# A change to a kernel

A Trainium2 kernel in raw Bass. Each change is traced through the code before it is run; then its result is given, and at the end why.

## The inputs

The reference program's inputs, by name, type and shape:

~~~text
x: float32 [16, 128, 128]
ctx_1024: float32 [16, 128, 128]
L0_attn_Wq_w: float32 [128, 128]
L0_attn_Wq_b: float32 [128]
L0_attn_Wk_w: float32 [128, 128]
L0_attn_Wk_b: float32 [128]
L0_attn_Wv_w: float32 [128, 128]
L0_attn_Wv_b: float32 [128]
L0_attn_convq_w: float32 [128, 128, 3]
L0_attn_convq_b: float32 [128]
L0_attn_convk_w: float32 [128, 128, 3]
L0_attn_convk_b: float32 [128]
L0_attn_qproj_w: float32 [128, 256]
L0_attn_qproj_b: float32 [128]
L0_attn_kproj_w: float32 [128, 256]
L0_attn_kproj_b: float32 [128]
L0_attn_tau1_w: float32 [256, 1, 3]
L0_attn_tau1_b: float32 [256]
L0_attn_tau2_w: float32 [16, 256, 1]
L0_attn_tau2_b: float32 [16]
L0_attn_del1_w: float32 [256, 1, 3]
L0_attn_del1_b: float32 [256]
L0_attn_del2_w: float32 [16, 256, 1]
L0_attn_del2_b: float32 [16]
L0_attn_out_w: float32 [128, 128]
L0_attn_out_b: float32 [128]
L0_xattn_w_igate: float32 [4, 384]
L0_xattn_b_igate: float32 [4]
L0_xattn_w_fgate: float32 [4, 384]
L0_xattn_b_fgate: float32 [4]
L0_xattn_ln_weight: float32 [128]
L0_ffn_weight: float32 [128, 128]
L0_ffn_bias: float32 [128]
~~~

## The kernel

This version passes the check below. Parts that the changes do not touch are left out, as marked.

~~~python
from contextlib import ExitStack
import concourse.bass as bass
from concourse import mybir
ALU = mybir.AluOpType
ACT = mybir.ActivationFunctionType
F32 = mybir.dt.float32
BF16 = mybir.dt.bfloat16
FP8 = mybir.dt.float8e4
AX_X = mybir.AxisListType.X
P = 128
B = 16
S = 128
D = 128
H = 16
DK = D // H
NH = 4
DH = D // NH
TAPS = 3
QB = 32
FP6_MAX = 7.5
FP8_STEP = 64.0
LN_EPS = 1e-5
CB = 4
NC = B // CB
CT = CB * S
G = 4
HG = H // G
PAIRS = B // 2
VP = 40
VB = H * VP
RING = 3
CW = DH + 1
GC = 2 * NH + NH
STEP = 8
CELL = 5
MASKED = -1e30
TURN = dict(mt=0, A=0, max=0, split=2, pv=2, pad=5, B=4, exp=4, dec=0, qk=2, c=2, keys=6)
AT = dict(att=27, y1=28, r1=29, x1=29, x1T=33, x1Te=33, gates=35, gab=35, l1=35, lf=35, F=37, g=37,
          gT=38, scan=38, spread=38, mask=42, nGT=40, d=41, em=41, hst=52, hn=52, hq=54, vs=54, rh=54, t=56, z2=56, bn2=57, r2=57,
          quant=58, x2b=58, xdT=61, xdTe=62, ffn=62, r3=63, out=64)
LAST = 2 * STEP * (PAIRS - 1) + max(AT.values())
def decoder_kernel(nc, x, ctx, Wq_w, Wq_b, Wk_w, Wk_b, Wv_w, Wv_b, convq_w, convq_b, convk_w, convk_b,
                   qproj_w, qproj_b, kproj_w, kproj_b, tau1_w, tau1_b, tau2_w, tau2_b, del1_w, del1_b,
                   del2_w, del2_b, out_w, out_b, w_igate, b_igate, w_fgate, b_fgate, ln_weight,
                   ffn_w, ffn_b, out):
    with ExitStack() as stack:
        def sb(name, shape, dt=F32):
            return stack.enter_context(nc.sbuf_tensor(name, shape, dt))
        def sem(name):
            return stack.enter_context(nc.semaphore(name))
        ps = [stack.enter_context(nc.psum_tensor(f"bank{i}", [P, 512], F32)) for i in range(8)]
# ... lines 52 to 76 left out
        xt = sb("xt", [P, B, D]); cin = sb("cin", [P, B, D])
        xTp = sb("xTp", [P, B, S + 2]); xTb = sb("xTb", [P, B, S])
        cT = sb("cT", [P, B, S]); ct = sb("ct", [P, B, NH, CW])
        gc = sb("gc", [P, B, 2 * NH]); cm = sb("cm", [P, B, NH])
        K = sb("K", [P, B, S]); Qm = sb("Qm", [P, HG, B, S])
        va = sb("va", [P, B, D]); ed = sb("ed", [P, B, H])
        u = sb("u", [P, 2, 2, 2, CT]); qf = sb("qf", [P, CB, S]); q2 = sb("q2", [P, CB, S]); th = sb("th", [P, CB, S])
        nm = sb("nm", [P, 2, H]); nr = sb("nr", [P, H]); nmt = sb("nmt", [P, 2, P], BF16); nmT = sb("nmT", [P, 2, P], BF16)
        prob = u[:, 1].rearrange("p n j (i s) -> p (n j) i s", i=HG)
        vp = sb("vp", [P, RING, VB]); ep = sb("ep", [P, RING, VB])
        rden = sb("rden", [P, 2, S]); attT = sb("attT", [P, 2, S])
        sq = sb("sq", [P, D]); ss1 = sb("ss1", [P, 2]); ln1 = sb("ln1", [P, 2]); rs1 = sb("rs1", [P, 2])
        x1 = sb("x1", [P, 3, 2, D]); x1T = sb("x1T", [P, 2, 2, S])
        gb = sb("gb", [P, 2, 2, 2 * NH]); gab = sb("gab", [P, 2, NH]); gl = sb("gl", [P, 2, NH]); lf = sb("lf", [P, 2, NH])
        fs = sb("fs", [P, 2, NH]); g = sb("g", [P, 2, 2, NH]); ng = sb("ng", [P, 2, NH])
        nG = sb("nG", [2 * NH, 2, S]); dd = sb("dd", [P, 2 * NH]); em = sb("em", [P, 2 * NH])
        cTm = sb("cTm", [P, 2, NH, S])
        gsum = sb("gsum", [P, 2, 2 * NH, S]); dec = sb("dec", [P, 2, NH, S]); cc = sb("cc", [P, 2, NH, S])
        n8 = sb("n8", [P, 8, 2 * NH]); hq = sb("hq", [P, 2 * NH, DH]); hw = sb("hw", [P, 2 * NH, DH])
        z2 = sb("z2", [P, 2, D]); st = sb("st", [P, 2, 6]); mv = sb("mv", [P, 2, 2]); ln2 = sb("ln2", [P, 2]); rs2 = sb("rs2", [P, 2])
        x2 = sb("x2", [P, 2, D]); x2b = sb("x2b", [P, 2, D])
        qs8 = sb("qs8", [P, 3, 2 * D // QB]); x8 = sb("x8", [P, 2, D], FP8); xd = sb("xd", [P, 2, D]); xdT = sb("xdT", [P, 2, S])
        ss3 = sb("ss3", [P, 2]); ln3 = sb("ln3", [P, 2]); rs3 = sb("rs3", [P, 2]); yo = sb("yo", [P, 2, 2, D])
        scr = [nc.dram_tensor(f"gate_sums_{i}", [2 * NH, S], F32).ap() for i in range(2)]
# ... lines 101 to 109 left out
        k_ps = sem("k_ps"); k_sb = sem("k_sb"); q_ps = sem("q_ps"); qf_sb = sem("qf_sb"); v_ps = sem("v_ps"); v_sb = sem("v_sb")
        tau_ps = sem("tau_ps"); th_sb = sem("th_sb"); del_ps = sem("del_ps"); dl_sb = sem("dl_sb"); dt_ps = sem("dt_ps"); ed_sb = sem("ed_sb")
        q2_sb = sem("q2_sb"); qm_sb = sem("qm_sb"); xb_sb = sem("xb_sb"); ct_sb = sem("ct_sb"); fb_sb = sem("fb_sb")
        a_ready = sem("a_ready"); maxed = sem("maxed"); msplit = sem("msplit"); mt_ps = sem("mt_ps"); mt_sb = sem("mt_sb")
        b_ready = sem("b_ready"); exps = sem("exps"); va_done = sem("va_done"); pv_done = sem("pv_done")
        att_done = sem("att_done"); y1_ps = sem("y1_ps"); r1_done = sem("r1_done"); x1_done = sem("x1_done")
        x1T_ps = sem("x1T_ps"); x1T_sb = sem("x1T_sb"); gates_ps = sem("gates_ps"); gab_done = sem("gab_done"); l1_done = sem("l1_done")
        lf_done = sem("lf_done"); F_ps = sem("F_ps"); g_done = sem("g_done"); gT_ps = sem("gT_ps"); nG_done = sem("nG_done")
        nGT_ps = sem("nGT_ps"); d_done = sem("d_done"); em_done = sem("em_done")
        keyed = sem("keyed"); sent = sem("sent"); spread = [sem("spread_even"), sem("spread_odd")]; masked = sem("masked"); decayed = sem("decayed"); qk_ready = sem("qk_ready"); c_done = sem("c_done")
        hst_ps = sem("hst_ps"); den_done = sem("den_done"); hq_done = sem("hq_done"); vs_done = sem("vs_done"); rh_done = sem("rh_done")
        t_done = sem("t_done"); z2_done = sem("z2_done"); bn2_done = sem("bn2_done"); r2_done = sem("r2_done"); x2_done = sem("x2_done")
        x2b_done = sem("x2b_done"); xd_done = sem("xd_done"); xdT_ps = sem("xdT_ps"); xdT_sb = sem("xdT_sb"); ffn_ps = sem("ffn_ps")
        r3_done = sem("r3_done"); y_done = sem("y_done"); stored = [sem("stored_even"), sem("stored_odd")]
        def due(slot, name):
            p, off = divmod(slot - AT[name], 2 * STEP)
            return p if off == 0 and 0 <= p < PAIRS else None
        block = stack.enter_context(nc.Block())
        @block.sync
        def _(sp):
            def x_chunk(c):
                sp.dma_start(xt[:, CB * c:CB * (c + 1), :], x[CB * c:CB * (c + 1)].rearrange("b s d -> s b d")).then_inc(x_in[c], 16)
            def c_chunk(c):
                sp.dma_start(cin[:, CB * c:CB * (c + 1), :], ctx[CB * c:CB * (c + 1)].rearrange("b s d -> s b d")).then_inc(c_in[c], 16)
            x_chunk(0)
            sp.dma_start(cq[:], convq_w.rearrange("o e k -> o (e k)")).then_inc(w_c, 16)
            sp.dma_start(ck[:], convk_w.rearrange("o e k -> o (e k)")).then_inc(w_c, 16)
            sp.dma_start(wq[:], Wq_w).then_inc(w_w, 16)
            sp.dma_start(wk[:], Wk_w).then_inc(w_w, 16)
            for i, v in enumerate((Wq_b, Wk_b, convq_b, convk_b, qproj_b, kproj_b)):
                sp.dma_start(cols[:, i:i + 1], v.rearrange("(c o) -> c o", o=1)).then_inc(w_col, 16)
            x_chunk(1)
            sp.dma_start(wv[:], Wv_w).then_inc(w_o, 16)
            sp.dma_start(wo[:], out_w).then_inc(w_o, 16)
            sp.dma_start(wf[:], ffn_w).then_inc(w_o, 16)
            c_chunk(0)
            x_chunk(2)
            c_chunk(1)
            x_chunk(3)
            c_chunk(2)
            c_chunk(3)
            for slot in range(LAST + 1):
                if (p := due(slot, "spread")) is not None:
                    sp.wait_ge(nG_done, p + 1)
                    if p >= 2:
                        sp.wait_ge(spread[p % 2], 16 * (p // 2))
                    sp.dma_start(scr[p % 2], nG[:, p % 2, :]).then_inc(sent, 16)
                    sp.wait_ge(sent, 16 * (p + 1))
                    if p >= 2:
                        sp.wait_ge(decayed, 2 * (p - 1))
                    sp.dma_start(gsum[:, p % 2].rearrange("p h s -> p (h s)"),
                                 scr[p % 2].rearrange("h s -> (h s)").partition_broadcast(P)).then_inc(spread[p % 2], 16)
                if (p := due(slot, "out")) is not None:
                    sp.wait_ge(y_done, p + 1)
                    sp.dma_start(out[2 * p:2 * p + 2].rearrange("b s d -> s b d"), yo[:, p % 2]).then_inc(stored[p % 2], 16)
            for s in stored:
                sp.wait_ge(s, 16 * (PAIRS // 2))
        @block.gpsimd
        def _(pool):
            pi = [0]
            def link(ins):
                pi[0] += 1
                ins.then_inc(pool_i, 1)
                pool.wait_ge(pool_i, pi[0])
# ... lines 174 to 232 left out
            def split_max(n):
                pool.wait_ge(maxed, G * (n + 1))
                if n >= 2:
                    pool.wait_ge(mt_ps, n - 1)
                v = nm[:, n % 2, :].rearrange("p (g i) -> p g i", g=G)
                r = nr[:].rearrange("p (g i) -> p g i", g=G)
                hi, mid, lo = (nmt[:, n % 2, :].rearrange("p (g c) -> p g c", g=G)[:, :, HG * j:HG * (j + 1)] for j in range(3))
                link(nc.gpsimd.tensor_copy(hi, v))
                link(nc.gpsimd.tensor_tensor(r, v, hi, ALU.subtract))
                link(nc.gpsimd.tensor_copy(mid, r))
                nc.gpsimd.tensor_tensor(lo, r, mid, ALU.subtract).then_inc(msplit, 1)
                pool.wait_ge(msplit, n + 1)
            def pad_values(n):
                if n == 0:
                    pool.wait_ge(ed_sb, 1)
                    pool.wait_ge(v_sb, NC)
                if n >= RING:
                    pool.wait_ge(pv_done, n - RING + 1)
                w = ed[:, n, :].unsqueeze(2).to_broadcast([P, H, DK])
                nc.gpsimd.tensor_tensor(vp[:, n % RING].rearrange("p (h c) -> p h c", c=VP)[:, :, 0:DK],
                                        va[:, n].rearrange("p (h d) -> p h d", d=DK), w, ALU.mult)
                nc.gpsimd.tensor_copy(ep[:, n % RING].rearrange("p (h c) -> p h c", c=VP)[:, :, 0:DK], w).then_inc(va_done, 1)
                pool.wait_ge(va_done, n + 1)
            def keys(m):
                pool.wait_ge(cT_sb, m // CB + 1)
                if m >= 2:
                    pool.wait_ge(qk_ready, m - 1)
                for h in range(NH):
                    hs = slice(DH * h, DH * (h + 1))
                    ins = nc.gpsimd.tensor_copy(cTm[hs, m % 2, h, :], cT[hs, m, :])
                ins.then_inc(keyed, 1)
                pool.wait_ge(keyed, m + 1)
            for slot in range(LAST + 1):
                n, t = divmod(slot, STEP)
                if t == TURN["split"] and n < B:
                    split_max(n)
                if t == TURN["pad"] and n < B:
                    pad_values(n)
                if t == TURN["keys"] and 0 <= n - CELL + 1 < B:
                    keys(n - CELL + 1)
                if (p := due(slot, "mask")) is not None:
                    pool.wait_ge(spread[p % 2], 16 * (p // 2 + 1))
                    nc.gpsimd.affine_select(out=gsum[:, p % 2], in_=gsum[:, p % 2], compare_op=ALU.is_ge, fill=MASKED, base=0,
                                            pattern=[[0, 2 * NH], [1, S]], channel_multiplier=-1).then_inc(masked, 1)
                    pool.wait_ge(masked, p + 1)
                if (p := due(slot, "z2")) is not None:
                    pool.wait_ge(t_done, p + 1)
# ... lines 280 to 293 left out
        def _(act):
            ai = [0]
            def link(ins):
                ai[0] += 1
                ins.then_inc(act_i, 1)
                act.wait_ge(act_i, ai[0])
# ... lines 300 to 308 left out
            def x_copy(c):
                act.wait_ge(xT_ps, c + 1)
                if c == 0:
                    act.wait_ge(id_done, 1)
                nc.scalar.activation(xTp[:, CB * c:CB * (c + 1), 1:S + 1], ps[0][:].rearrange("p (b s) -> p b s", b=CB),
                                     ACT.Copy).then_inc(xT_sb, 1)
            def heads(c):
                act.wait_ge(tau_ps, c + 1)
                if c > 0:
                    act.wait_ge(q2_sb, c)
                nc.scalar.activation(th[:].rearrange("p b s -> p (b s)"), ps[5][:], ACT.Tanh, bias=t2c[:, 0:1],
                                     scale=0.5).then_inc(th_sb, 1)
                act.wait_ge(del_ps, c + 1)
                if c >= 2:
                    act.wait_ge(dt_ps, c - 1)
                nc.scalar.activation(dl[:, c % 2, :], ps[6][:, 0:S], ACT.Tanh, bias=d2c[:, 0:1], scale=0.5).then_inc(dl_sb, 1)
# ... lines 325 to 352 left out
            act.wait_ge(consts, 1)
            act.wait_ge(dt_ps, NC)
            nc.scalar.activation(ed[:], ps[7][:].rearrange("p (b h) -> p b h", h=32)[:, :, 0:H], ACT.Exp, scale=0.5,
                                 bias=halfc[:, 0:1]).then_inc(ed_sb, 1)
            def square(v, src, dst):
                return nc.scalar.activation(sq[:], src, ACT.Square, accum_out=dst[:, v:v + 1])
            def rstd(dst, ln, src, scale):
                link(nc.scalar.activation(ln, src, ACT.Ln, bias=epsc[:, 0:1], scale=scale))
                return nc.scalar.activation(dst, ln, ACT.Exp, scale=-0.5)
            for slot in range(LAST + 1):
                n, t = divmod(slot, STEP)
                if t == TURN["mt"] and 1 <= n <= B:
                    m = n - 1
                    act.wait_ge(mt_ps, n)
                    if m >= 2:
                        act.wait_ge(b_ready, G * (m - 1))
                    nc.scalar.activation(nmT[:, m % 2, :], ps[7][:, 0:P // 2].bitcast(BF16), ACT.Copy).then_inc(mt_sb, 1)
                if t == TURN["dec"] and 0 <= n - CELL < B:
                    m = n - CELL
                    act.wait_ge(masked, m // 2 + 1)
                    if m >= 2:
                        act.wait_ge(c_done, m - 1)
                    for h in range(NH):
                        ins = nc.scalar.activation(dec[:, m % 2, h, :], gsum[:, (m // 2) % 2, NH * (m % 2) + h, :], ACT.Exp,
                                                   bias=g[:, (m // 2) % 2, m % 2, h:h + 1])
                    ins.then_inc(decayed, 1)
                if t == TURN["exp"] and 1 <= n <= B:
                    act.wait_ge(b_ready, G * n)
                    if n >= 2:
                        act.wait_ge(pv_done, n - 1)
                    for gg in range(G):
                        nc.scalar.activation(prob[:, gg].rearrange("p i s -> p (i s)"), ps[gg][:], ACT.Exp,
                                             scale=0.5 * float(DK) ** -0.5).then_inc(exps, 1)
                if (p := due(slot, "r1")) is not None:
                    act.wait_ge(y1_ps, p + 1)
                    if p > 0:
                        act.wait_ge(x1_done, p)
                    for v in range(2):
                        link(square(v, ps[5][:, D * v:D * (v + 1)], ss1))
                    rstd(rs1[:], ln1[:], ss1[:], 1.0 / D).then_inc(r1_done, 1)
                if (p := due(slot, "x1Te")) is not None:
                    act.wait_ge(x1T_ps, p + 1)
                    if p >= 2:
                        act.wait_ge(qk_ready, 2 * (p - 1))
                    nc.scalar.activation(x1T[:, p % 2].rearrange("p b s -> p (b s)"), ps[5][:, 2 * D:4 * D],
                                         ACT.Copy).then_inc(x1T_sb, 1)
                if (p := due(slot, "l1")) is not None:
                    act.wait_ge(gab_done, p + 1)
# ... lines 401 to 417 left out
                if (p := due(slot, "xdTe")) is not None:
                    act.wait_ge(xdT_ps, p + 1)
                    nc.scalar.activation(xdT[:].rearrange("p b s -> p (b s)"), ps[6][:, 0:2 * S], ACT.Copy).then_inc(xdT_sb, 1)
                if (p := due(slot, "r3")) is not None:
                    act.wait_ge(ffn_ps, p + 1)
                    if p > 0:
                        act.wait_ge(y_done, p)
                    for v in range(2):
                        link(square(v, ps[6][:, 2 * D + D * v:2 * D + D * (v + 1)], ss3))
                    rstd(rs3[:], ln3[:], ss3[:], 1.0 / D).then_inc(r3_done, 1)
        @block.tensor
        def _(pe):
            mm = nc.tensor.matmul
            def x_turn(c):
                pe.wait_ge(x_in[c], 16)
                if c > 0:
                    pe.wait_ge(xT_sb, c)
                for b in range(CB):
                    ins = nc.tensor.transpose(ps[0][:, S * b:S * (b + 1)], xt[:, CB * c + b, :], ident[:])
                ins.then_inc(xT_ps, 1)
# ... lines 438 to 492 left out
            def delta_turn(c):
                pe.wait_ge(dl_sb, c + 1)
                nc.tensor.transpose(ps[7][:, S * c:S * (c + 1)], dl[:, c % 2, :], ident[:]).then_inc(dt_ps, 1)
# ... lines 496 to 533 left out
            delta_turn(NC - 1)
            pe.wait_ge(xT_sb, NC); pe.wait_ge(cT_sb, NC); pe.wait_ge(qf_sb, NC); pe.wait_ge(k_sb, NC)
            pe.wait_ge(v_sb, NC); pe.wait_ge(th_sb, NC); pe.wait_ge(ed_sb, 1); pe.wait_ge(gc_sb, NC)
            pe.wait_ge(pads, 1)
            def scores(n):
                if n % CB == 0:
                    pe.wait_ge(qm_sb, n // CB + 1)
                if n == 1:
                    pe.wait_ge(maxed, G)
                if n >= 2:
                    pe.wait_ge(exps, G * (n - 1))
                for i in range(HG):
                    for gg in range(G):
                        r = slice(32 * gg, 32 * (gg + 1))
                        ins = mm(ps[gg][:, S * i:S * (i + 1)], Qm[r, i, n, :], K[r, n, :], start=True, stop=True)
                        if i == HG - 1:
                            ins.then_inc(a_ready, 1)
            def scores_t(n):
                pe.wait_ge(maxed, G * min(n + 2, B))
                if n == B - 1:
                    pe.wait_ge(exps, G * n)
                for gg in range(G):
                    r = slice(32 * gg, 32 * (gg + 1))
                    mm(ps[gg][:].rearrange("p (i s) -> p i s", i=HG), K[r, n, :], Qm[r, :, n, :], start=True, stop=False)
                pe.wait_ge(mt_sb, n + 1)
                for i in range(HG):
                    for gg in range(G):
                        r = slice(32 * gg, 32 * (gg + 1))
                        ins = mm(ps[gg][:, S * i:S * (i + 1)], sel[r, i, :], nmT[r, n % 2, :], start=False, stop=(i == HG - 1))
                        if i == HG - 1:
                            ins.then_inc(b_ready, 1)
            def values(n):
                pe.wait_ge(exps, G * (n + 1))
                pe.wait_ge(va_done, n + 1)
                if n % 2 == 0 and n > 0:
                    pe.wait_ge(att_done, n // 2)
                for k, src in enumerate((vp, ep)):
                    o = S * (2 * k + n % 2)
                    for t in range(HG):
                        for j in range(G):
                            w = G * VP * j + 32 * t
                            ins = mm(ps[4][32 * j:32 * (j + 1), o:o + S], src[:, n % RING, w:w + 32], prob[:, j, t, :],
                                     start=(t == 0 and n % 2 == 0 and k == 0), stop=(t == HG - 1), skip_group_check=True)
                ins.then_inc(pv_done, 1)
            for slot in range(LAST + 1):
                n, t = divmod(slot, STEP)
                if t == TURN["mt"] and 1 <= n <= B:
                    pe.wait_ge(msplit, n)
                    if n - 1 - CELL >= 0:
                        pe.wait_ge(c_done, n - CELL)
                    if n >= 2:
                        pe.wait_ge(mt_sb, n - 1)
                    nc.tensor.transpose(ps[7][:, 0:P // 2].bitcast(BF16), nmt[:, (n - 1) % 2, :], identb[:]).then_inc(mt_ps, 1)
                if t == TURN["A"] and n < B:
                    scores(n)
                if t == TURN["pv"] and 2 <= n <= B + 1:
                    values(n - 2)
                if t == TURN["qk"] and 0 <= n - CELL < B:
                    m = n - CELL
                    p, v = m // 2, m % 2
                    pe.wait_ge(x1T_sb, p + 1)
                    pe.wait_ge(keyed, m + 1)
                    if n <= B:
                        pe.wait_ge(mt_sb, n)
                    if m > 0:
                        pe.wait_ge(c_done, m)
                    for h in range(NH):
                        ins = mm(ps[7][:, S * h:S * (h + 1)], cTm[:, m % 2, h, :], x1T[:, p % 2, v, :], start=True, stop=True)
                    ins.then_inc(qk_ready, 1)
                if t == TURN["B"] and 1 <= n <= B:
                    scores_t(n - 1)
                if (p := due(slot, "y1")) is not None:
                    pe.wait_ge(att_done, p + 1)
                    if p == 0:
                        pe.wait_ge(xb_sb, NC)
                    else:
                        pe.wait_ge(d_done, p)
# ... lines 611 to 628 left out
                if (p := due(slot, "gT")) is not None:
                    pe.wait_ge(g_done, p + 1)
                    nc.tensor.transpose(ps[5][0:2 * NH, P:2 * P], ng[:].rearrange("p b h -> p (b h)"), ident[:]).then_inc(gT_ps, 1)
                if (p := due(slot, "nGT")) is not None:
                    pe.wait_ge(nG_done, p + 1)
                    nc.tensor.transpose(ps[5][:, 32:32 + 2 * NH], nG[:, p % 2, :], ident[0:2 * NH, 0:2 * NH]).then_inc(nGT_ps, 1)
                if (p := due(slot, "hst")) is not None:
                    pe.wait_ge(c_done, 2 * p + 2)
                    pe.wait_ge(ct_sb, (2 * p + 1) // CB + 1)
                    if p > 0:
                        pe.wait_ge(y_done, p)
                    for v in range(2):
                        for h in range(NH):
                            o = CW * (NH * v + h)
                            ins = mm(ps[6][:, o:o + CW], cc[:, v, h, :], ct[:, 2 * p + v, h, :], start=True, stop=True)
                    ins.then_inc(hst_ps, 1)
                if (p := due(slot, "xdT")) is not None:
                    pe.wait_ge(xd_done, p + 1)
                    for v in range(2):
# ... lines 648 to 657 left out
        def _(dve):
            di = [0]
            def link(ins):
                di[0] += 1
                ins.then_inc(dve_i, 1)
                dve.wait_ge(dve_i, di[0])
            def quantise(src, out8, outd, s, blocks):
                link(nc.vector.tensor_reduce(s[:, 0], src, AX_X, ALU.max, apply_absolute_value=True))
                link(nc.vector.tensor_scalar(s[:, 1], s[:, 0], FP8_STEP / FP6_MAX, FP8_STEP * 1e-30, ALU.mult, ALU.max))
                link(nc.vector.reciprocal(s[:, 2], s[:, 1]))
                link(nc.vector.tensor_tensor(out8, src, s[:, 2].unsqueeze(2).to_broadcast([P, blocks, QB]), ALU.mult, saturate=False))
                return nc.vector.tensor_tensor(outd, out8, s[:, 1].unsqueeze(2).to_broadcast([P, blocks, QB]), ALU.mult)
            def blocks(t):
                return t.rearrange("p (b k) -> p b k", k=QB)
            def convolve(c, n):
                cs = slice(CB * c, CB * (c + 1))
                for j in range(2):
                    dve.wait_ge(tap, 4 * c + 2 * n + j + 1)
                    o = u[:, c % 2, n, j, :].rearrange("p (b s) -> p b s", b=CB)
                    link(nc.vector.scalar_tensor_tensor(o, xTp[:, cs, 0:S], dw[:, n, j, 0:1], o, ALU.mult, ALU.add))
                    nc.vector.scalar_tensor_tensor(o, xTp[:, cs, 2:S + 2], dw[:, n, j, 2:3], o, ALU.mult, ALU.add).then_inc(conv, 1)
            def gate_queries(c):
                dve.wait_ge(th_sb, c + 1)
                dve.wait_ge(qf_sb, c + 1)
                if c > 0:
                    dve.wait_ge(qm_sb, c)
                nc.vector.scalar_tensor_tensor(q2[:].rearrange("p b s -> p (b s)"), th[:].rearrange("p b s -> p (b s)"), 1.0,
                                               qf[:].rearrange("p b s -> p (b s)"), ALU.add, ALU.mult).then_inc(q2_sb, 1)
                dve.wait_ge(q2_sb, c + 1)
                for i in range(HG):
                    ins = nc.vector.tensor_scalar(Qm[:, i, CB * c:CB * (c + 1), :], q2[:], own[:, i:i + 1], None, ALU.mult)
                ins.then_inc(qm_sb, 1)
            for n in range(2):
                dve.wait_ge(ab_ps, n + 1)
# ... lines 692 to 754 left out
            def pair(bank, lo):
                return ps[bank][:, lo:lo + 2 * D].rearrange("p (b d) -> p b d", b=2)
            for slot in range(LAST + 1):
                n, t = divmod(slot, STEP)
                if t == TURN["max"] and n < B:
                    dve.wait_ge(a_ready, G * (n + 1))
                    if n >= 2:
                        dve.wait_ge(msplit, n - 1)
                    for gg in range(G):
                        nc.vector.tensor_reduce(nm[:, n % 2, HG * gg:HG * (gg + 1)], ps[gg][:].rearrange("p (h s) -> p h s", h=HG),
                                                AX_X, ALU.max, negate=True).then_inc(maxed, 1)
                if (p := due(slot, "att")) is not None:
                    dve.wait_ge(pv_done, 2 * (p + 1))
                    link(nc.vector.reciprocal(rden[:], pair(4, 2 * S)))
                    if p > 0:
                        dve.wait_ge(y1_ps, p)
                    nc.vector.tensor_tensor(attT[:], pair(4, 0), rden[:], ALU.mult).then_inc(att_done, 1)
                if (p := due(slot, "x1")) is not None:
                    dve.wait_ge(r1_done, p + 1)
                    if p >= 3:
                        dve.wait_ge(z2_done, p - 2)
                    for v in range(2):
                        ins = nc.vector.tensor_scalar(x1[:, p % 3, v, :], ps[5][:, D * v:D * (v + 1)], rs1[:, v:v + 1], None, ALU.mult)
                    ins.then_inc(x1_done, 1)
                if (p := due(slot, "gab")) is not None:
                    dve.wait_ge(gates_ps, p + 1)
                    link(nc.vector.tensor_tensor(gb[:, p % 2], ps[5][:, 0:4 * NH].rearrange("p (b g) -> p b g", b=2),
# ... lines 782 to 803 left out
                        dve.wait_ge(em_done, p)
                    nc.vector.tensor_tensor(dd[:], ps[5][:, 32:32 + 2 * NH], fs[:].rearrange("p b h -> p (b h)"),
                                            ALU.subtract).then_inc(d_done, 1)
                if t == TURN["c"] and 0 <= n - CELL < B:
                    m = n - CELL
                    dve.wait_ge(qk_ready, m + 1)
                    dve.wait_ge(decayed, m + 1)
                    if m >= 2:
                        dve.wait_ge(hst_ps, m // 2)
                    nc.vector.scalar_tensor_tensor(cc[:, m % 2].rearrange("p h s -> p (h s)"), ps[7][:], float(DH) ** -0.5,
                                                   dec[:, m % 2].rearrange("p h s -> p (h s)"), ALU.mult, ALU.mult).then_inc(c_done, 1)
                hv = ps[6][:, 0:2 * NH * CW].rearrange("p (h d) -> p h d", d=CW)
                if (p := due(slot, "hn")) is not None:
                    dve.wait_ge(hst_ps, p + 1)
                    dve.wait_ge(em_done, p + 1)
                    link(nc.vector.tensor_tensor(n8[:, 0, :], hv[:, :, DH], em[:], ALU.max))
                    link(nc.vector.scalar_tensor_tensor(n8[:, 0, :], hv[:, :, DH], -1.0, n8[:, 0, :], ALU.mult, ALU.max))
# ... lines 821 to 852 left out
                    fold = "p b (k e) -> p (b k) e"
                    quantise(x2[:].rearrange(fold, e=QB), x8[:].rearrange(fold, e=QB), xd[:].rearrange(fold, e=QB), qs8,
                             2 * D // QB).then_inc(xd_done, 1)
                if (p := due(slot, "out")) is not None:
                    dve.wait_ge(r3_done, p + 1)
                    if p >= 2:
                        dve.wait_ge(stored[p % 2], 16 * (p // 2))
                    for v in range(2):
                        ins = nc.vector.tensor_scalar(yo[:, p % 2, v, :], ps[6][:, 2 * D + D * v:2 * D + D * (v + 1)],
                                                      rs3[:, v:v + 1], None, ALU.mult)
                    ins.then_inc(y_done, 1)
_INS = ['x', 'ctx_1024'] + ['L0_attn_' + n for n in (
    'Wq_w', 'Wq_b', 'Wk_w', 'Wk_b', 'Wv_w', 'Wv_b', 'convq_w', 'convq_b', 'convk_w', 'convk_b', 'qproj_w', 'qproj_b',
    'kproj_w', 'kproj_b', 'tau1_w', 'tau1_b', 'tau2_w', 'tau2_b', 'del1_w', 'del1_b', 'del2_w', 'del2_b', 'out_w',
    'out_b')] + ['L0_xattn_' + n for n in ('w_igate', 'b_igate', 'w_fgate', 'b_fgate', 'ln_weight')] + [
    'L0_ffn_weight', 'L0_ffn_bias']
_OUTS = [((16, 128, 128), 'float32')]
def kernel(**inputs):
# ... lines 871 to 876 left out
    for name in _INS:
        a = _np.ascontiguousarray(inputs[name])
        arrays[f"in_{name}_dram"] = a
        args.append(nc.dram_tensor(f"in_{name}_dram", a.shape, _mybir.dt.from_np(a.dtype), kind="ExternalInput").ap())
    for i, (shape, dtype) in enumerate(_OUTS):
        dt = _mybir.dt.from_np(_np.dtype(dtype))
        args.append(nc.dram_tensor(f"out_{i}_dram", shape, dt, kind="ExternalOutput").ap())
# ... lines 884 to 888 left out
~~~

## The check

Each version is built for the chip and then run in the instruction-level simulator with its race detector on. The run must end, and the outputs must be finite and agree with the reference within bounds. A version can fail by a data race, a semaphore race, a deadlock, NaN or inf, wrong values, a read of memory that it has not written, or a refusal by the build. The simulator fills memory that was never written with NaN and refuses most reads of bytes that still belong to an earlier tile. The race detector takes semaphore waits and drains, with what follows from them, as order. Queue order serves between TensorE's matmuls and transposes, except in the row-tile case below; on another engine it does not order a compute instruction's write after an earlier compute instruction's read, whatever the distance. It also counts as data races, when nothing orders them, two engines on one PSUM bank and 32-partition quadrant, reads included; two matmuls from different row tiles of one tiling mode into one bank and quadrant; and two Pool instructions in which different Q7 cores both read or both write the same 16 partitions, the cores being counted from each operand's start partition. A wait on an engine's compute instruction covers its earlier compute instructions. Most reads of SBUF or PSUM bytes last written under another tensor's name are refused, padding included.

## Change 1, to the kernel above

~~~diff
--- before.py
+++ after.py
@@ -31,14 +31,13 @@
 RING = 3
 CW = DH + 1
 GC = 2 * NH + NH
+MASKED = -1e30
 STEP = 8
-CELL = 5
-MASKED = -1e30
-TURN = dict(mt=0, A=0, max=0, split=2, pv=2, pad=5, B=4, exp=4, dec=0, qk=2, c=2, keys=6)
-AT = dict(att=27, y1=28, r1=29, x1=29, x1T=33, x1Te=33, gates=35, gab=35, l1=35, lf=35, F=37, g=37,
-          gT=38, scan=38, spread=38, mask=42, nGT=40, d=41, em=41, hst=52, hn=52, hq=54, vs=54, rh=54, t=56, z2=56, bn2=57, r2=57,
-          quant=58, x2b=58, xdT=61, xdTe=62, ffn=62, r3=63, out=64)
-LAST = 2 * STEP * (PAIRS - 1) + max(AT.values())
+TURN = dict(A=0, max=0, split=1, km=-4, mt=8, mte=8, B=11, exp=12, pad=3, pv=16, keys=39, dec=40, qk=42, c=42)
+AT = dict(att=25, y1=29, r1=29, x1T=33, x1Te=33, gates=33, gab=33, l1=33, lf=35, F=36, g=36,
+          gT=36, scan=36, spread=38, mask=40, nGT=38, d=39, em=39, hst0=50, hst1=50, hn=50, hq=50, vs=52, rh=52, t=55, z2=55, bn2=56, r2=56,
+          quant=56, x2b=56, xdT=59, xdTe=59, ffn=59, r3=62, out=64)
+LAST = max(STEP * (B - 1) + max(TURN.values()), 2 * STEP * (PAIRS - 1) + max(AT.values()))
 def decoder_kernel(nc, x, ctx, Wq_w, Wq_b, Wk_w, Wk_b, Wv_w, Wv_b, convq_w, convq_b, convk_w, convk_b,
                    qproj_w, qproj_b, kproj_w, kproj_b, tau1_w, tau1_b, tau2_w, tau2_b, del1_w, del1_b,
                    del2_w, del2_b, out_w, out_b, w_igate, b_igate, w_fgate, b_fgate, ln_weight,
@@ -78,20 +77,21 @@
         xTp = sb("xTp", [P, B, S + 2]); xTb = sb("xTb", [P, B, S])
         cT = sb("cT", [P, B, S]); ct = sb("ct", [P, B, NH, CW])
         gc = sb("gc", [P, B, 2 * NH]); cm = sb("cm", [P, B, NH])
-        K = sb("K", [P, B, S]); Qm = sb("Qm", [P, HG, B, S])
+        K = sb("K", [P, B, S]); Q = sb("Q", [P, B, S]); Qm = sb("Qm", [P, HG, B, S]); km = sb("km", [P, 2, HG, S])
         va = sb("va", [P, B, D]); ed = sb("ed", [P, B, H])
-        u = sb("u", [P, 2, 2, 2, CT]); qf = sb("qf", [P, CB, S]); q2 = sb("q2", [P, CB, S]); th = sb("th", [P, CB, S])
+        u = sb("u", [P, 2, 2, 2, CT]); qf = sb("qf", [P, CB, S]); th = sb("th", [P, CB, S])
         nm = sb("nm", [P, 2, H]); nr = sb("nr", [P, H]); nmt = sb("nmt", [P, 2, P], BF16); nmT = sb("nmT", [P, 2, P], BF16)
         prob = u[:, 1].rearrange("p n j (i s) -> p (n j) i s", i=HG)
         vp = sb("vp", [P, RING, VB]); ep = sb("ep", [P, RING, VB])
         rden = sb("rden", [P, 2, S]); attT = sb("attT", [P, 2, S])
-        sq = sb("sq", [P, D]); ss1 = sb("ss1", [P, 2]); ln1 = sb("ln1", [P, 2]); rs1 = sb("rs1", [P, 2])
+        sq = sb("sq", [P, 2, D]); ss1 = sb("ss1", [P, 2]); ln1 = sb("ln1", [P, 2]); rs1 = sb("rs1", [P, 2])
         x1 = sb("x1", [P, 3, 2, D]); x1T = sb("x1T", [P, 2, 2, S])
         gb = sb("gb", [P, 2, 2, 2 * NH]); gab = sb("gab", [P, 2, NH]); gl = sb("gl", [P, 2, NH]); lf = sb("lf", [P, 2, NH])
         fs = sb("fs", [P, 2, NH]); g = sb("g", [P, 2, 2, NH]); ng = sb("ng", [P, 2, NH])
         nG = sb("nG", [2 * NH, 2, S]); dd = sb("dd", [P, 2 * NH]); em = sb("em", [P, 2 * NH])
         cTm = sb("cTm", [P, 2, NH, S])
-        gsum = sb("gsum", [P, 2, 2 * NH, S]); dec = sb("dec", [P, 2, NH, S]); cc = sb("cc", [P, 2, NH, S])
+        gsum = u[:, 0].rearrange("p n j (h s) -> p n (j h) s", s=S)
+        dec = xt[:, 0:2 * NH].rearrange("p (v h) s -> p v h s", v=2); cc = xt[:, 2 * NH:4 * NH].rearrange("p (v h) s -> p v h s", v=2)
         n8 = sb("n8", [P, 8, 2 * NH]); hq = sb("hq", [P, 2 * NH, DH]); hw = sb("hw", [P, 2 * NH, DH])
         z2 = sb("z2", [P, 2, D]); st = sb("st", [P, 2, 6]); mv = sb("mv", [P, 2, 2]); ln2 = sb("ln2", [P, 2]); rs2 = sb("rs2", [P, 2])
         x2 = sb("x2", [P, 2, D]); x2b = sb("x2b", [P, 2, D])
@@ -110,9 +110,9 @@
         k_ps = sem("k_ps"); k_sb = sem("k_sb"); q_ps = sem("q_ps"); qf_sb = sem("qf_sb"); v_ps = sem("v_ps"); v_sb = sem("v_sb")
         tau_ps = sem("tau_ps"); th_sb = sem("th_sb"); del_ps = sem("del_ps"); dl_sb = sem("dl_sb"); dt_ps = sem("dt_ps"); ed_sb = sem("ed_sb")
         q2_sb = sem("q2_sb"); qm_sb = sem("qm_sb"); xb_sb = sem("xb_sb"); ct_sb = sem("ct_sb"); fb_sb = sem("fb_sb")
-        a_ready = sem("a_ready"); maxed = sem("maxed"); msplit = sem("msplit"); mt_ps = sem("mt_ps"); mt_sb = sem("mt_sb")
+        km_done = sem("km_done"); a_ready = sem("a_ready"); maxed = sem("maxed"); msplit = sem("msplit"); mt_ps = sem("mt_ps"); mt_sb = sem("mt_sb")
         b_ready = sem("b_ready"); exps = sem("exps"); va_done = sem("va_done"); pv_done = sem("pv_done")
-        att_done = sem("att_done"); y1_ps = sem("y1_ps"); r1_done = sem("r1_done"); x1_done = sem("x1_done")
+        att_done = sem("att_done"); y1_ps = sem("y1_ps"); x1_done = sem("x1_done")
         x1T_ps = sem("x1T_ps"); x1T_sb = sem("x1T_sb"); gates_ps = sem("gates_ps"); gab_done = sem("gab_done"); l1_done = sem("l1_done")
         lf_done = sem("lf_done"); F_ps = sem("F_ps"); g_done = sem("g_done"); gT_ps = sem("gT_ps"); nG_done = sem("nG_done")
         nGT_ps = sem("nGT_ps"); d_done = sem("d_done"); em_done = sem("em_done")
@@ -120,10 +120,13 @@
         hst_ps = sem("hst_ps"); den_done = sem("den_done"); hq_done = sem("hq_done"); vs_done = sem("vs_done"); rh_done = sem("rh_done")
         t_done = sem("t_done"); z2_done = sem("z2_done"); bn2_done = sem("bn2_done"); r2_done = sem("r2_done"); x2_done = sem("x2_done")
         x2b_done = sem("x2b_done"); xd_done = sem("xd_done"); xdT_ps = sem("xdT_ps"); xdT_sb = sem("xdT_sb"); ffn_ps = sem("ffn_ps")
-        r3_done = sem("r3_done"); y_done = sem("y_done"); stored = [sem("stored_even"), sem("stored_odd")]
+        y_done = sem("y_done"); stored = [sem("stored_even"), sem("stored_odd")]
         def due(slot, name):
             p, off = divmod(slot - AT[name], 2 * STEP)
             return p if off == 0 and 0 <= p < PAIRS else None
+        def turn(slot, name):
+            n, off = divmod(slot - TURN[name], STEP)
+            return n if off == 0 and 0 <= n < B else None
         block = stack.enter_context(nc.Block())
         @block.sync
         def _(sp):
@@ -242,6 +245,15 @@
                 link(nc.gpsimd.tensor_copy(mid, r))
                 nc.gpsimd.tensor_tensor(lo, r, mid, ALU.subtract).then_inc(msplit, 1)
                 pool.wait_ge(msplit, n + 1)
+            def mask_keys(n):
+                if n == 0:
+                    pool.wait_ge(k_sb, NC)
+                    pool.wait_ge(fb_sb, 1)
+                if n >= 2:
+                    pool.wait_ge(a_ready, G * (n - 1))
+                nc.gpsimd.tensor_tensor(km[:, n % 2], K[:, n, :].unsqueeze(1).to_broadcast([P, HG, S]),
+                                        own[:].unsqueeze(2).to_broadcast([P, HG, S]), ALU.mult).then_inc(km_done, 1)
+                pool.wait_ge(km_done, n + 1)
             def pad_values(n):
                 if n == 0:
                     pool.wait_ge(ed_sb, 1)
@@ -263,13 +275,14 @@
                 ins.then_inc(keyed, 1)
                 pool.wait_ge(keyed, m + 1)
             for slot in range(LAST + 1):
-                n, t = divmod(slot, STEP)
-                if t == TURN["split"] and n < B:
+                if (n := turn(slot, "split")) is not None:
                     split_max(n)
-                if t == TURN["pad"] and n < B:
+                if (n := turn(slot, "km")) is not None:
+                    mask_keys(n)
+                if (n := turn(slot, "pad")) is not None:
                     pad_values(n)
-                if t == TURN["keys"] and 0 <= n - CELL + 1 < B:
-                    keys(n - CELL + 1)
+                if (m := turn(slot, "keys")) is not None:
+                    keys(m)
                 if (p := due(slot, "mask")) is not None:
                     pool.wait_ge(spread[p % 2], 16 * (p // 2 + 1))
                     nc.gpsimd.affine_select(out=gsum[:, p % 2], in_=gsum[:, p % 2], compare_op=ALU.is_ge, fill=MASKED, base=0,
@@ -355,20 +368,17 @@
             nc.scalar.activation(ed[:], ps[7][:].rearrange("p (b h) -> p b h", h=32)[:, :, 0:H], ACT.Exp, scale=0.5,
                                  bias=halfc[:, 0:1]).then_inc(ed_sb, 1)
             def square(v, src, dst):
-                return nc.scalar.activation(sq[:], src, ACT.Square, accum_out=dst[:, v:v + 1])
+                return nc.scalar.activation(sq[:, v, :], src, ACT.Square, accum_out=dst[:, v:v + 1])
             def rstd(dst, ln, src, scale):
                 link(nc.scalar.activation(ln, src, ACT.Ln, bias=epsc[:, 0:1], scale=scale))
                 return nc.scalar.activation(dst, ln, ACT.Exp, scale=-0.5)
             for slot in range(LAST + 1):
-                n, t = divmod(slot, STEP)
-                if t == TURN["mt"] and 1 <= n <= B:
-                    m = n - 1
-                    act.wait_ge(mt_ps, n)
+                if (m := turn(slot, "mte")) is not None:
+                    act.wait_ge(mt_ps, m + 1)
                     if m >= 2:
                         act.wait_ge(b_ready, G * (m - 1))
                     nc.scalar.activation(nmT[:, m % 2, :], ps[7][:, 0:P // 2].bitcast(BF16), ACT.Copy).then_inc(mt_sb, 1)
-                if t == TURN["dec"] and 0 <= n - CELL < B:
-                    m = n - CELL
+                if (m := turn(slot, "dec")) is not None:
                     act.wait_ge(masked, m // 2 + 1)
                     if m >= 2:
                         act.wait_ge(c_done, m - 1)
@@ -376,20 +386,24 @@
                         ins = nc.scalar.activation(dec[:, m % 2, h, :], gsum[:, (m // 2) % 2, NH * (m % 2) + h, :], ACT.Exp,
                                                    bias=g[:, (m // 2) % 2, m % 2, h:h + 1])
                     ins.then_inc(decayed, 1)
-                if t == TURN["exp"] and 1 <= n <= B:
-                    act.wait_ge(b_ready, G * n)
-                    if n >= 2:
-                        act.wait_ge(pv_done, n - 1)
+                if (n := turn(slot, "exp")) is not None:
+                    act.wait_ge(b_ready, G * (n + 1))
+                    if n > 0:
+                        act.wait_ge(pv_done, n)
                     for gg in range(G):
                         nc.scalar.activation(prob[:, gg].rearrange("p i s -> p (i s)"), ps[gg][:], ACT.Exp,
                                              scale=0.5 * float(DK) ** -0.5).then_inc(exps, 1)
                 if (p := due(slot, "r1")) is not None:
                     act.wait_ge(y1_ps, p + 1)
-                    if p > 0:
-                        act.wait_ge(x1_done, p)
-                    for v in range(2):
-                        link(square(v, ps[5][:, D * v:D * (v + 1)], ss1))
-                    rstd(rs1[:], ln1[:], ss1[:], 1.0 / D).then_inc(r1_done, 1)
+                    for v in range(2):
+                        ins = square(v, ps[5][:, D * v:D * (v + 1)], ss1)
+                    link(ins)
+                    link(rstd(rs1[:], ln1[:], ss1[:], 1.0 / D))
+                    if p >= 3:
+                        act.wait_ge(z2_done, p - 2)
+                    for v in range(2):
+                        ins = nc.scalar.activation(x1[:, p % 3, v, :], ps[5][:, D * v:D * (v + 1)], ACT.Copy, scale=rs1[:, v:v + 1])
+                    ins.then_inc(x1_done, 1)
                 if (p := due(slot, "x1Te")) is not None:
                     act.wait_ge(x1T_ps, p + 1)
                     if p >= 2:
@@ -420,11 +434,16 @@
                     nc.scalar.activation(xdT[:].rearrange("p b s -> p (b s)"), ps[6][:, 0:2 * S], ACT.Copy).then_inc(xdT_sb, 1)
                 if (p := due(slot, "r3")) is not None:
                     act.wait_ge(ffn_ps, p + 1)
-                    if p > 0:
-                        act.wait_ge(y_done, p)
-                    for v in range(2):
-                        link(square(v, ps[6][:, 2 * D + D * v:2 * D + D * (v + 1)], ss3))
-                    rstd(rs3[:], ln3[:], ss3[:], 1.0 / D).then_inc(r3_done, 1)
+                    for v in range(2):
+                        ins = square(v, ps[6][:, 2 * D + D * v:2 * D + D * (v + 1)], ss3)
+                    link(ins)
+                    link(rstd(rs3[:], ln3[:], ss3[:], 1.0 / D))
+                    if p >= 2:
+                        act.wait_ge(stored[p % 2], 16 * (p // 2))
+                    for v in range(2):
+                        ins = nc.scalar.activation(yo[:, p % 2, v, :], ps[6][:, 2 * D + D * v:2 * D + D * (v + 1)], ACT.Copy,
+                                                   scale=rs3[:, v:v + 1])
+                    ins.then_inc(y_done, 1)
         @block.tensor
         def _(pe):
             mm = nc.tensor.matmul
@@ -535,23 +554,31 @@
             pe.wait_ge(xT_sb, NC); pe.wait_ge(cT_sb, NC); pe.wait_ge(qf_sb, NC); pe.wait_ge(k_sb, NC)
             pe.wait_ge(v_sb, NC); pe.wait_ge(th_sb, NC); pe.wait_ge(ed_sb, 1); pe.wait_ge(gc_sb, NC)
             pe.wait_ge(pads, 1)
+            begun = dict(A=0, B=0, mt=0, qk=0)
+            def score_banks_free():
+                if begun["A"]:
+                    pe.wait_ge(maxed, G * begun["A"])
+                if begun["B"]:
+                    pe.wait_ge(exps, G * begun["B"])
+            def last_bank_free():
+                if begun["mt"]:
+                    pe.wait_ge(mt_sb, begun["mt"])
+                if begun["qk"]:
+                    pe.wait_ge(c_done, begun["qk"])
             def scores(n):
                 if n % CB == 0:
+                    pe.wait_ge(q2_sb, n // CB + 1)
+                pe.wait_ge(km_done, n + 1)
+                score_banks_free()
+                begun["A"] += 1
+                for gg in range(G):
+                    r = slice(32 * gg, 32 * (gg + 1))
+                    mm(ps[gg][:].rearrange("p (i s) -> p i s", i=HG), Q[r, n, :], km[r, n % 2], start=True, stop=True).then_inc(a_ready, 1)
+            def scores_t(n):
+                if n % CB == 0:
                     pe.wait_ge(qm_sb, n // CB + 1)
-                if n == 1:
-                    pe.wait_ge(maxed, G)
-                if n >= 2:
-                    pe.wait_ge(exps, G * (n - 1))
-                for i in range(HG):
-                    for gg in range(G):
-                        r = slice(32 * gg, 32 * (gg + 1))
-                        ins = mm(ps[gg][:, S * i:S * (i + 1)], Qm[r, i, n, :], K[r, n, :], start=True, stop=True)
-                        if i == HG - 1:
-                            ins.then_inc(a_ready, 1)
-            def scores_t(n):
-                pe.wait_ge(maxed, G * min(n + 2, B))
-                if n == B - 1:
-                    pe.wait_ge(exps, G * n)
+                score_banks_free()
+                begun["B"] += 1
                 for gg in range(G):
                     r = slice(32 * gg, 32 * (gg + 1))
                     mm(ps[gg][:].rearrange("p (i s) -> p i s", i=HG), K[r, n, :], Qm[r, :, n, :], start=True, stop=False)
@@ -576,32 +603,26 @@
                                      start=(t == 0 and n % 2 == 0 and k == 0), stop=(t == HG - 1), skip_group_check=True)
                 ins.then_inc(pv_done, 1)
             for slot in range(LAST + 1):
-                n, t = divmod(slot, STEP)
-                if t == TURN["mt"] and 1 <= n <= B:
-                    pe.wait_ge(msplit, n)
-                    if n - 1 - CELL >= 0:
-                        pe.wait_ge(c_done, n - CELL)
-                    if n >= 2:
-                        pe.wait_ge(mt_sb, n - 1)
-                    nc.tensor.transpose(ps[7][:, 0:P // 2].bitcast(BF16), nmt[:, (n - 1) % 2, :], identb[:]).then_inc(mt_ps, 1)
-                if t == TURN["A"] and n < B:
+                if (n := turn(slot, "mt")) is not None:
+                    pe.wait_ge(msplit, n + 1)
+                    last_bank_free()
+                    begun["mt"] += 1
+                    nc.tensor.transpose(ps[7][:, 0:P // 2].bitcast(BF16), nmt[:, n % 2, :], identb[:]).then_inc(mt_ps, 1)
+                if (n := turn(slot, "A")) is not None:
                     scores(n)
-                if t == TURN["pv"] and 2 <= n <= B + 1:
-                    values(n - 2)
-                if t == TURN["qk"] and 0 <= n - CELL < B:
-                    m = n - CELL
+                if (n := turn(slot, "pv")) is not None:
+                    values(n)
+                if (m := turn(slot, "qk")) is not None:
                     p, v = m // 2, m % 2
                     pe.wait_ge(x1T_sb, p + 1)
                     pe.wait_ge(keyed, m + 1)
-                    if n <= B:
-                        pe.wait_ge(mt_sb, n)
-                    if m > 0:
-                        pe.wait_ge(c_done, m)
+                    last_bank_free()
+                    begun["qk"] += 1
                     for h in range(NH):
                         ins = mm(ps[7][:, S * h:S * (h + 1)], cTm[:, m % 2, h, :], x1T[:, p % 2, v, :], start=True, stop=True)
                     ins.then_inc(qk_ready, 1)
-                if t == TURN["B"] and 1 <= n <= B:
-                    scores_t(n - 1)
+                if (n := turn(slot, "B")) is not None:
+                    scores_t(n)
                 if (p := due(slot, "y1")) is not None:
                     pe.wait_ge(att_done, p + 1)
                     if p == 0:
@@ -632,16 +653,16 @@
                 if (p := due(slot, "nGT")) is not None:
                     pe.wait_ge(nG_done, p + 1)
                     nc.tensor.transpose(ps[5][:, 32:32 + 2 * NH], nG[:, p % 2, :], ident[0:2 * NH, 0:2 * NH]).then_inc(nGT_ps, 1)
-                if (p := due(slot, "hst")) is not None:
-                    pe.wait_ge(c_done, 2 * p + 2)
-                    pe.wait_ge(ct_sb, (2 * p + 1) // CB + 1)
-                    if p > 0:
-                        pe.wait_ge(y_done, p)
-                    for v in range(2):
+                for v in range(2):
+                    if (p := due(slot, f"hst{v}")) is not None:
+                        pe.wait_ge(c_done, 2 * p + v + 1)
+                        pe.wait_ge(ct_sb, (2 * p + v) // CB + 1)
+                        if p > 0:
+                            pe.wait_ge(y_done, p)
                         for h in range(NH):
                             o = CW * (NH * v + h)
                             ins = mm(ps[6][:, o:o + CW], cc[:, v, h, :], ct[:, 2 * p + v, h, :], start=True, stop=True)
-                    ins.then_inc(hst_ps, 1)
+                        ins.then_inc(hst_ps, 1)
                 if (p := due(slot, "xdT")) is not None:
                     pe.wait_ge(xd_done, p + 1)
                     for v in range(2):
@@ -679,13 +700,12 @@
             def gate_queries(c):
                 dve.wait_ge(th_sb, c + 1)
                 dve.wait_ge(qf_sb, c + 1)
-                if c > 0:
-                    dve.wait_ge(qm_sb, c)
-                nc.vector.scalar_tensor_tensor(q2[:].rearrange("p b s -> p (b s)"), th[:].rearrange("p b s -> p (b s)"), 1.0,
+                cs = slice(CB * c, CB * (c + 1))
+                nc.vector.scalar_tensor_tensor(Q[:, cs, :].rearrange("p b s -> p (b s)"), th[:].rearrange("p b s -> p (b s)"), 1.0,
                                                qf[:].rearrange("p b s -> p (b s)"), ALU.add, ALU.mult).then_inc(q2_sb, 1)
                 dve.wait_ge(q2_sb, c + 1)
                 for i in range(HG):
-                    ins = nc.vector.tensor_scalar(Qm[:, i, CB * c:CB * (c + 1), :], q2[:], own[:, i:i + 1], None, ALU.mult)
+                    ins = nc.vector.tensor_scalar(Qm[:, i, cs, :], Q[:, cs, :], own[:, i:i + 1], None, ALU.mult)
                 ins.then_inc(qm_sb, 1)
             for n in range(2):
                 dve.wait_ge(ab_ps, n + 1)
@@ -755,8 +775,7 @@
             def pair(bank, lo):
                 return ps[bank][:, lo:lo + 2 * D].rearrange("p (b d) -> p b d", b=2)
             for slot in range(LAST + 1):
-                n, t = divmod(slot, STEP)
-                if t == TURN["max"] and n < B:
+                if (n := turn(slot, "max")) is not None:
                     dve.wait_ge(a_ready, G * (n + 1))
                     if n >= 2:
                         dve.wait_ge(msplit, n - 1)
@@ -769,13 +788,6 @@
                     if p > 0:
                         dve.wait_ge(y1_ps, p)
                     nc.vector.tensor_tensor(attT[:], pair(4, 0), rden[:], ALU.mult).then_inc(att_done, 1)
-                if (p := due(slot, "x1")) is not None:
-                    dve.wait_ge(r1_done, p + 1)
-                    if p >= 3:
-                        dve.wait_ge(z2_done, p - 2)
-                    for v in range(2):
-                        ins = nc.vector.tensor_scalar(x1[:, p % 3, v, :], ps[5][:, D * v:D * (v + 1)], rs1[:, v:v + 1], None, ALU.mult)
-                    ins.then_inc(x1_done, 1)
                 if (p := due(slot, "gab")) is not None:
                     dve.wait_ge(gates_ps, p + 1)
                     link(nc.vector.tensor_tensor(gb[:, p % 2], ps[5][:, 0:4 * NH].rearrange("p (b g) -> p b g", b=2),
@@ -804,17 +816,16 @@
                         dve.wait_ge(em_done, p)
                     nc.vector.tensor_tensor(dd[:], ps[5][:, 32:32 + 2 * NH], fs[:].rearrange("p b h -> p (b h)"),
                                             ALU.subtract).then_inc(d_done, 1)
-                if t == TURN["c"] and 0 <= n - CELL < B:
-                    m = n - CELL
+                if (m := turn(slot, "c")) is not None:
                     dve.wait_ge(qk_ready, m + 1)
                     dve.wait_ge(decayed, m + 1)
                     if m >= 2:
-                        dve.wait_ge(hst_ps, m // 2)
+                        dve.wait_ge(hst_ps, m - 1)
                     nc.vector.scalar_tensor_tensor(cc[:, m % 2].rearrange("p h s -> p (h s)"), ps[7][:], float(DH) ** -0.5,
                                                    dec[:, m % 2].rearrange("p h s -> p (h s)"), ALU.mult, ALU.mult).then_inc(c_done, 1)
                 hv = ps[6][:, 0:2 * NH * CW].rearrange("p (h d) -> p h d", d=CW)
                 if (p := due(slot, "hn")) is not None:
-                    dve.wait_ge(hst_ps, p + 1)
+                    dve.wait_ge(hst_ps, 2 * (p + 1))
                     dve.wait_ge(em_done, p + 1)
                     link(nc.vector.tensor_tensor(n8[:, 0, :], hv[:, :, DH], em[:], ALU.max))
                     link(nc.vector.scalar_tensor_tensor(n8[:, 0, :], hv[:, :, DH], -1.0, n8[:, 0, :], ALU.mult, ALU.max))
@@ -853,14 +864,6 @@
                     fold = "p b (k e) -> p (b k) e"
                     quantise(x2[:].rearrange(fold, e=QB), x8[:].rearrange(fold, e=QB), xd[:].rearrange(fold, e=QB), qs8,
                              2 * D // QB).then_inc(xd_done, 1)
-                if (p := due(slot, "out")) is not None:
-                    dve.wait_ge(r3_done, p + 1)
-                    if p >= 2:
-                        dve.wait_ge(stored[p % 2], 16 * (p // 2))
-                    for v in range(2):
-                        ins = nc.vector.tensor_scalar(yo[:, p % 2, v, :], ps[6][:, 2 * D + D * v:2 * D + D * (v + 1)],
-                                                      rs3[:, v:v + 1], None, ALU.mult)
-                    ins.then_inc(y_done, 1)
 _INS = ['x', 'ctx_1024'] + ['L0_attn_' + n for n in (
     'Wq_w', 'Wq_b', 'Wk_w', 'Wk_b', 'Wv_w', 'Wv_b', 'convq_w', 'convq_b', 'convk_w', 'convk_b', 'qproj_w', 'qproj_b',
     'kproj_w', 'kproj_b', 'tau1_w', 'tau1_b', 'tau2_w', 'tau2_b', 'del1_w', 'del1_b', 'del2_w', 'del2_b', 'out_w',
~~~

### Trace

1. Hunks in the diff's order.
   - Constants: `CELL` goes. `TURN` gets per-stage offsets, among them `km=-4`, `mt=8`, `B=11`, `pv=16`, `qk=42`. `AT` is renumbered, `x1` goes, `hst` splits into `hst0`/`hst1`, and `LAST` becomes a max.
   - Buffers: `Q` [P,16,128] and `km` [P,2,4,128] are added, `q2` goes, `sq` doubles. `gsum` becomes a view of `u[:, 0]`; `dec` and `cc` become views of `xt`.
   - Semaphores: `km_done` is added; `r1_done` and `r3_done` go. `turn(slot, name)` is added.
   - Pool: new `mask_keys`; the loop uses `turn`.
   - ACT: `square` writes `sq[:, v, :]`; ACT now makes `x1` and `yo`; `mte`, `dec` and `exp` use `turn`.
   - PE: `begun` counters guard banks 0-3 and 7. `scores` is one matmul per row group from `Q` and `km`. `hst` runs per v.
   - DVE: `gate_queries` writes `Q`; the `x1` and `out` blocks go; `c` and `hn` count `hst_ps` per batch.

2. Does every name still resolve in the printed code? `due(slot, "x1")` and `due(slot, "hst")` are both gone; `f"hst{v}"` gives keys that exist. `AT["r1"]`, `AT["r3"]` and `AT["out"]` are still used, by ACT and by SP. The printed uses of `q2`, `r1_done`, `r3_done` and `CELL` are all removed. Lines 438 to 533, 611 to 628 and others are left out and are not guessed at.

3. Space per partition: removed are `q2` 2048, `gsum` 8192, `dec` 4096 and `cc` 4096, together 18432 bytes. Added are `Q` 8192, `km` 4096 and 512 for `sq`, together 12800. The total falls by 5632 bytes, so growth cannot refuse the build.

4. View shapes. `u[:, 0]` is [P,2,2,512]; splitting 512 into h=4, s=128 gives [P,2,8,128], the old `gsum` shape. `xt[:, 0:8]` and `xt[:, 8:16]` each give [P,2,4,128]. The shapes fit.

5. Operands of `scores`. The moving operand `km[r, n % 2]` is 32 partitions by 4 × 128 = 512 columns, and the output is one 2 KiB bank. That meets the one-bank limit in the Trainium skill's PSUM page. Each row group `gg` writes its own bank `ps[gg]`, so two row tiles never share one. The Pool multiply reads `K` and `own` and writes `km`, all SBUF, so GpSimd's lack of a PSUM port does not matter.

6. Who writes `km` before `scores(0)` reads it? PE at slot 0: `turn(0, "mt")` computes divmod(-8, 8) = (-1, 0), and n = -1 is rejected by `0 <= n < B`. `turn(0, "A")` gives n = 0, so `scores(0)` runs. It waits `q2_sb >= 1`, then `pe.wait_ge(km_done, n + 1)`, that is `km_done >= 1`. `score_banks_free()` adds nothing, since both counters are 0.

7. When does Pool run `mask_keys(0)`? `turn(slot, "km")` computes divmod(slot + 4, 8).
   - Slot 0: (0, 4), so None. Slots 1, 2, 3: offsets 5, 6, 7, so None.
   - Slot 4: (1, 0), so n = 1. Slot 12: n = 2. Slot 116: n = 15. Slot 124: n = 16, None.
   
   n = 0 would need slot -4, and the loop is `for slot in range(LAST + 1)`, starting at 0. LAST is max(120 + 42, 112 + 64) = 176, which does not help at the low end.

8. Might `mask_keys(0)` be called elsewhere, in a left-out part? The name is new, so any call must be a diff line. The only one is `mask_keys(n)` in the loop. The hunk headers agree: the hunk that defines it ends at old 248 / new 260, and the next starts at old 263 / new 275, both an offset of 12, so no inserted line lies between them. There is no prologue call.

9. Could the n = 1 increment free PE instead? Pool's loop tests `split` first. At slot 1, `turn(1, "split")` gives n = 0, and `split_max(0)` starts with `pool.wait_ge(maxed, G * (n + 1))`, that is `maxed >= 4`. `maxed` is raised only by DVE's max stage, which at slot 0 waits `a_ready >= 4`. `a_ready` is raised only by `scores`, and `scores(0)` is held at `km_done >= 1`. `km_done` is raised only by `mask_keys`, whose first call is at slot 4, behind slot 1 on Pool.
   
   The cycle is Pool on `maxed`, DVE on `a_ready`, PE on `km_done`, and `km_done` behind Pool.

10. Even without the wait at slot 1, slot 4 would stop Pool. `mask_keys(1)` increments `km_done` to 1 and then waits `pool.wait_ge(km_done, n + 1)`, that is 2, which nothing else can supply. Its `n == 0` waits on `k_sb` and `fb_sb` would be skipped as well. Two separate stops follow from the same missing trip.

11. Other engines at this point. ACT's first loop stage is `mte` at slot 8, waiting `mt_ps >= 1`; PE's transpose at slot 8 is behind slot 0. SP's first `spread` is at slot 38 and waits `nG_done >= 1`, far downstream. None can feed the cycle.

12. Can a race come before the stop? In the preamble the changed writes are those of `gate_queries`. It dropped its wait on `qm_sb`, which protected the reused `q2`. `Q[:, cs, :]` is now a fresh slice per chunk, so no write meets an earlier read, and the `Qm` writes wait `q2_sb >= c + 1`. `heads(c)` still waits `q2_sb >= c` before rewriting `th`. The aliases `gsum`, `dec` and `cc` are first touched at slots 38 to 42, which are never reached.

13. Would the later parts be a competing fault? `c` for m = 2 waits `hst_ps >= 1`, raised by `hst0` of pair 0, and `hn` waits 2(p + 1), which matches one increment per v. ACT writes `x1` after `link(rstd(...))`, so the scale read is ordered; `yo` also waits on `stored`. With `score_banks_free`, values such as `maxed >= 4` and `exps >= 4` match completed trips. These close, and none is reached.

14. Weighing. The missing trip n = 0 of `mask_keys` holds on every schedule, because `km=-4` places it before slot 0. PE, DVE and Pool then wait on each other at the first batch. No race or refusal in the printed lines comes earlier. The forecast is a deadlock.

Verdict before the run: it deadlocks (chance of passing: 3 in 100).

### Result

The version deadlocked.

~~~text
DeadlockException: Deadlock detected!
simulate(): machine quiescent with 41 timeline(s) still parked — deadlock:
  core 0 I-1654: parked on SemWait { wait: SyncWait { sync_type: semaphore, id: 161, ant_name: Some("km_done"), wait_mode: sem_ge_imm, wait_value: Some(1), wait_reg: None }, receive_overhead_ns: 29 }
  core 0 I-212: parked on SemWait { wait: SyncWait { sync_type: semaphore, id: 163, ant_name: Some("maxed"), wait_mode: sem_ge_imm, wait_value: Some(4), wait_reg: None }, receive_overhead_ns: 35 }
  core 0 I-3381: parked on SemWait { wait: SyncWait { sync_type: semaphore, id: 162, ant_name: Some("a_ready"), wait_mode: sem_ge_imm, wait_value: Some(4), wait_reg: None }, receive_overhead_ns: 7 }
[cut]
~~~

## Trying a fix

Steps 7 and 9 found it: PE parks on `km_done` 1, Pool on `maxed` 4, DVE on `a_ready` 4; the message is cut after these. `km=-4` needs slot -4. Pool's loop must begin there, which keeps the early mask. No other printed offset is negative.

~~~diff
--- before.py
+++ after.py
@@ -275,5 +275,5 @@
                 ins.then_inc(keyed, 1)
                 pool.wait_ge(keyed, m + 1)
-            for slot in range(LAST + 1):
+            for slot in range(min(TURN.values()), LAST + 1):
                 if (n := turn(slot, "split")) is not None:
                     split_max(n)
~~~

At slot -4 Pool runs `mask_keys(0)`; slot 4 brings `km_done` to 2, and slot 12 waits `a_ready >= 4`, which `scores(0)` supplies. `turn` and `due` reject negative indices, so no other stage gains a trip. No buffer grows. The remaining risk is what the early stop hid: the compressed `AT` order in left-out stages, the aliases on `u` and `xt`, and whether `fb_sb` covers `own`. The printed counts close, so a pass is likely. Chance of passing: 80 in 100.

The patched version passed the check.

The pass confirms that the missing trip was the whole of what the check refused; the patched version was not run on a chip. The patch cures the fault: it adds the missing instruction and its own waits, loosens no wait of another engine and gives up no part of the change. Slots -3 to -1 issue nothing. The try's "must begin there" is too strict: by the printed code, a call `mask_keys(0)` just before Pool's loop would supply the same trip.

## Why change 1 failed

The rule is from the code: a stage whose offset is below the loop's first slot loses trips. The original kernel was safe because `scores` read `K` and `Qm` directly, with no `km` stage.

A chip would hang too (not run): the Trainium skill's page on debugging hangs lists unsatisfiable semaphore waits as a cause.

The trace in hindsight. Step 7 decided it, and step 9 gave the exact cycle. Two side numbers are off. Step 2 calls lines 438 to 533 left out, but the markers cover 438 to 492 and 496 to 533, and `delta_turn` between them is printed; nothing depends on it. Step 8 says the defining hunk "ends at old 248 / new 260"; its header `-242,6 +245,15` ends it at old 247 / new 259. The offset of 12 and the conclusion stand. The word "only" in step 9 also speaks of left-out lines of the kernel; the message bears it out, since the waits for `maxed` 4 and `a_ready` 4 were still parked at the end. The failing run did not test the later parts in step 13; the patched version keeps their slots, and its pass leaves no fault there that the check finds.

To carry over. When a stage of a software-pipelined loop gets a new slot offset, compute the slot of its trip 0 and compare it with the loop's first slot. If it lies before, look for prologue calls that issue every lost trip, ahead of any wait on the issuing engine that depends on it.
